# A change to a kernel

A Trainium2 kernel in Tile. Each change is traced through the code before it is run; then its result is given, and at the end why.

## The inputs

From the reference program:

~~~python
kernel_name = 'mk_hybrid_d2_jaxref_r8_1fa5bc'
~~~

The reference program's inputs, by name, type and shape:

~~~text
L0_attn_a_x: float32 [32, 256, 128]
L0_attn_a_ln_gamma: float32 [128]
L0_attn_a_ln_beta: float32 [128]
L0_attn_a_in_w_f: float32 [512, 128]
L0_attn_a_conv_w_f: float32 [256, 1, 4]
L0_attn_a_conv_b_f: float32 [256]
L0_attn_a_xp_w_f: float32 [40, 256]
L0_attn_a_dtp_w_f: float32 [256, 8]
L0_attn_a_dtp_b_f: float32 [256]
L0_attn_a_A_log_f: float32 [256, 16]
L0_attn_a_D_f: float32 [256]
L0_attn_a_out_w_f: float32 [128, 256]
L0_attn_a_in_w_b: float32 [512, 128]
L0_attn_a_conv_w_b: float32 [256, 1, 4]
L0_attn_a_conv_b_b: float32 [256]
L0_attn_a_xp_w_b: float32 [40, 256]
L0_attn_a_dtp_w_b: float32 [256, 8]
L0_attn_a_dtp_b_b: float32 [256]
L0_attn_a_A_log_b: float32 [256, 16]
L0_attn_a_D_b: float32 [256]
L0_attn_a_out_w_b: float32 [128, 256]
L0_attn_a_proj_w: float32 [128, 256]
L0_attn_a_proj_b: float32 [128]
L0_attn_b_A: float32 [128, 128]
L0_attn_b_B: float32 [128, 128]
L0_attn_b_C: float32 [128, 128]
L0_attn_b_gamma: float32 [128]
L0_attn_b_beta: float32 [128]
L0_ffn_dw_kernel: float32 [128, 1, 3]
L0_ffn_dw_bias: float32 [128]
L0_ffn_pw_w: float32 [128, 128]
L0_ffn_pw_b: float32 [128]
L0_ffn_router_w: float32 [8, 128]
L0_ffn_router_b: float32 [8]
L0_ffn_expert_w: float32 [8, 128, 128]
L0_ffn_expert_b: float32 [8, 128]
L0_ffn_out_w: float32 [128, 128]
L0_ffn_out_b: float32 [128]
L0_ffn_norm_w: float32 [128]
L0_ffn_ff_down_w: float32 [32, 128]
L0_ffn_ff_down_b: float32 [32]
L0_ffn_ff_up_w: float32 [128, 32]
L0_ffn_ff_up_b: float32 [128]
L1_attn_a_qkv_w: float32 [128, 384]
L1_attn_a_qkv_b: float32 [384]
L1_attn_a_rq_w: float32 [128, 32]
L1_attn_a_rq_b: float32 [32]
L1_attn_a_rkv_w: float32 [128, 64]
L1_attn_a_rkv_b: float32 [64]
L1_attn_a_rout_w: float32 [32, 128]
L1_attn_a_rout_b: float32 [128]
L1_attn_a_out_w: float32 [128, 128]
L1_attn_a_out_b: float32 [128]
L1_attn_a_gl_w: float32 [8, 1]
L1_attn_a_gr_w: float32 [8, 1]
L1_attn_b_Wq: float32 [128, 128]
L1_attn_b_Wk: float32 [128, 128]
L1_attn_b_Wv: float32 [128, 128]
L1_attn_b_Wo: float32 [128, 128]
L1_ffn_ln_gamma: float32 [128]
L1_ffn_ln_beta: float32 [128]
L1_ffn_router_w: float32 [128, 8]
L1_ffn_gate_up_w: float32 [8, 128, 1024]
L1_ffn_down_w: float32 [8, 512, 128]
L1_ffn_shared_gate_up_w: float32 [128, 256]
L1_ffn_shared_down_w: float32 [128, 128]
~~~

## The kernel

This version passes the check below. Parts that the changes do not touch are left out, as marked.

~~~python
# ... lines 1 to 4 stand in the diff
import concourse.bacc as bacc
import concourse.bass as bass
import concourse.tile as tile
from concourse import mybir
from concourse._compat import with_exitstack
# ... lines 10 to 15 stand in the diff
PSUM = bass.MemoryType.PSUM
P = 128
B, L = 32, 256
NT = B * L
CH = 512
NCH = NT // CH
DI, DS, DTR, DCONV = 256, 16, 8, 4
E = 8
# ... lines 24 to 29 stand in the diff
    first: Any
    second: Any
    window: bool
    own: int
class Packed:
    def __init__(self):
        self.parts, self.at, self.n = [], {}, 0
    def add(self, name, a):
        a = np.asarray(a)
        a = a.reshape(a.shape[0], -1)
        self.parts.append(a)
        self.at[name] = (self.n, a.shape[0], a.shape[1])
        self.n += a.shape[1]
    def array(self, rows):
        out = np.zeros((rows, self.n), np.float32)
        for (start, r, w), a in zip(self.at.values(), self.parts):
            out[:r, start : start + w] = a
        return out
    def view(self, t, name):
        start, r, w = self.at[name]
        return t[0:r, start : start + w]
# ... lines 51 to 60 left out
def pack_inputs(i):
    mam, com, att, row, taps = (Packed() for _ in range(5))
# ... lines 63 to 114 left out
    att.add("rout_b", col(i[p + "rout_b"]))
    att.add("aout", i[p + "out_w"])
    att.add("aout_b", col(i[p + "out_b"]))
    for n in ("gl", "gr"):
        g = np.zeros((H, HD, H, HD), np.float32)
        for h in range(H):
            g[h, :, h, :] = i[p + n + "_w"]
        att.add(n, g.reshape(P, P))
    p = "L1_attn_b_"
    swap = np.arange(P) ^ 1
    for n in ("Wq", "Wk"):
        for x in range(2):
            att.add(f"{n}{x}", spaced(i[p + n].T, x))
            att.add(f"{n}s{x}", spaced(i[p + n][swap].T, x))
    att.add("Wv", i[p + "Wv"].T)
    att.add("Wo", i[p + "Wo"].T)
    p = "L1_ffn_"
    att.add("f1_g", col(i[p + "ln_gamma"]))
    att.add("f1_b", col(i[p + "ln_beta"]))
# ... lines 134 to 141 stand in the diff
    c.add("ident", np.eye(P, dtype=np.float32))
    c.add("center", np.eye(P, dtype=np.float32) - np.float32(1.0 / P))
    c.add("mean", np.full((P, 1), 1.0 / P, np.float32))
    c.add("mhalf", np.full((P, 8), -0.5, np.float32))
    c.add("states", (np.arange(P)[:, None] % 32 == np.arange(32)[None]).astype(np.float32))
    c1 = Packed()
    c1.add("rev", np.tile(np.arange(E, 0, -1, dtype=np.float32), (P, 4)))
    feat = np.arange(P)
    par = (feat[:, None] // 16) % 2 == np.arange(2)[None]
    c1.add("par", par.astype(np.float32))
    c1.add("ninth", (feat[:, None] % 16 == HD).astype(np.float32))
    for x in range(2):
        pk, dn = np.zeros((2, 8, 16, H, HD), np.float32)
        for h in range(8):
            pk[h, :HD, 8 * x + h, :] = np.eye(HD)
# ... lines 157 to 162 stand in the diff
        for j in range(2):
            h = 2 * pr + j
            rv[j * NLAT : (j + 1) * NLAT, pr, h * HD : (h + 1) * HD] = 1.0
    c1.add("rvmask", rv)
    half = HD // 2
    inv = np.float32(10000.0) ** (-np.arange(half, dtype=np.float32) * np.float32(2.0) / np.float32(HD))
    ang = (np.arange(L, dtype=np.float32)[:, None] * inv[None]).astype(np.float32)
    at = (feat % HD) // 2
    used = (feat % 16 < HD)[:, None]
    cos = np.cos(ang)[:, at].T * used
    sin = np.sin(ang)[:, at].T * np.where(feat % 2 == 0, -1.0, 1.0)[:, None] * used
    c1.add("cosq", cos * SCALE)
    c1.add("sinq", sin * SCALE)
    c1.add("cosk", cos)
    c1.add("sink", sin)
    q = np.arange(P)[:, None]
    k = np.arange(L)[None]
# ... lines 180 to 182 left out
    first = (k < q)[:, :P]
    window = (k < q1) & (k >= q1 - P) & (k >= 1)
    lat = np.arange(NLAT)[None]
    masks = np.concatenate(
        [
            np.eye(P),
            add_mask(first, 4),
# ... lines 190 to 195 left out
        axis=1,
    ).astype(ml_dtypes.bfloat16)
    return c, c1, masks
@with_exitstack
def hybrid_kernel(ctx: ExitStack, tc, x_d, out_d, d, packs):
    nc = tc.nc
    mam, com, att, row, tap, cst, cst1 = (packs[k] for k in ("mam", "com", "att", "row", "tap", "cst", "cst1"))
# ... lines 203 to 209 stand in the diff
        nc.sync.dma_start(xs[c], x_d[:, c * CH : (c + 1) * CH])
    nc.scalar.dma_start(row_t, d["row"].partition_broadcast(P))
    late_t = {}
# ... lines 213 to 219 stand in the diff
    ident = K("ident")
    def two(ap):
        return ap.rearrange("p (b t) -> p b t", b=2)
    def spread_rstd(pool, ps, sq, eps):
        vps = ps.tile([P, CH], F32, tag="m", name="vps")
        for t in range(4):
            nc.tensor.matmul(vps[:, t : t + 1], sq[:, t * P : (t + 1) * P], K("mean"), start=True, stop=True)
        var = pool.tile([P, 4], F32, tag="ln_var", name="var")
        nc.vector.tensor_scalar_add(var, vps[:, 0:4], eps)
        rstd = pool.tile([P, 4], F32, tag="ln_rstd", name="rstd")
        nc.gpsimd.tensor_tensor(rstd, var, K("mhalf")[:, 0:4], ALU.pow)
        rb = ps.tile([P, CH], F32, tag="m", name="rb")
        for t in range(4):
            nc.tensor.matmul(
                rb[:, t * P : (t + 1) * P], rstd[:, t : t + 1].to_broadcast([P, P]), ident, start=True, stop=True
            )
        return rb
    def norm(pool, ps, src):
        cps = ps.tile([P, CH], F32, tag="m", name="cps")
        nc.tensor.matmul(cps, K("center"), src, start=True, stop=True)
        sq = pool.tile([P, CH], F32, tag="ln_sq", name="sq")
        nc.scalar.activation(sq, cps, AF.Square)
        xc = pool.tile([P, CH], F32, tag="ln_xc", name="xc")
        nc.scalar.copy(xc, cps)
        return xc, spread_rstd(pool, ps, sq, 1e-5)
    def layernorm_steps(pool, ps, src, out):
        cps = ps.tile([P, CH], F32, tag="m", name="cps")
        nc.tensor.matmul(cps, K("center"), src, start=True, stop=True)
        sq = pool.tile([P, CH], F32, tag="ln_sq", name="sq", bufs=1)
        nc.scalar.activation(sq, cps, AF.Square)
        xc = pool.tile([P, CH], F32, tag="ln_xc", name="xc", bufs=1)
        nc.scalar.copy(xc, cps)
        yield
        vps = ps.tile([P, CH], F32, tag="m", name="vps")
        for t in range(4):
            nc.tensor.matmul(vps[:, t : t + 1], sq[:, t * P : (t + 1) * P], K("mean"), start=True, stop=True)
        var = pool.tile([P, 4], F32, tag="ln_var", name="var")
        nc.vector.tensor_scalar_add(var, vps[:, 0:4], 1e-5)
        rstd = pool.tile([P, 4], F32, tag="ln_rstd", name="rstd")
        nc.gpsimd.tensor_tensor(rstd, var, K("mhalf")[:, 0:4], ALU.pow)
# ... lines 260 to 268 stand in the diff
        xc, rb = norm(pool, ps, src)
        nc.vector.tensor_mul(out, xc, rb)
    def pipeline(make, every, count=NCH):
        active, c, n = [], 0, 0
        while c < count or active:
            if c < count and n % every == 0:
                active.append(make(c))
                c += 1
            n += 1
            for g in list(active):
                if next(g, "end") == "end":
                    active.remove(g)
    with ExitStack() as ph:
# ... lines 282 to 288 stand in the diff
        with tc.tile_pool(name="mtap", bufs=1) as tp, tc.tile_pool(name="mprep", bufs=2, space=PSUM) as pp:
            tap_t = tp.tile([P, tap.n], F32, name="tap_t")
            nc.scalar.dma_start(tap_t, d["tap"].partition_broadcast(P))
            for k, s in enumerate("fb"):
                wconv[s] = wp.tile([P, DCONV, DI], F32, name="wconv" + s)
                at, _, w = tap.at[s]
                taps = tap_t[:, at : at + w].rearrange("p (j c) -> p j c", j=DCONV)
# ... lines 296 to 299 left out
                A[s] = wp.tile([P, 32], F32, name="A" + s)
                nc.vector.tensor_scalar_mul(A[s], ea, -1.0)
                wout[s] = wp.tile([P, 2, P], F32, name="wout" + s)
                skip[s] = wp.tile([P, 2, P], F32, name="skip" + s)
                pw = M("proj").rearrange("p (h o) -> p h o", h=2)[:, k, :]
                for h in range(2):
                    wps = pp.tile([P, CH], F32, tag="w", name="wps")
                    nc.tensor.matmul(wps[:, 0:P], M("out" + s)[:, h * P : (h + 1) * P], pw, start=True, stop=True)
                    nc.vector.tensor_copy(wout[s][:, h, :], wps[:, 0:P])
                    nc.vector.tensor_scalar_mul(skip[s][:, h, :], ident, M("D" + s)[:, h : h + 1])
        PAD = DCONV - 1
        NX = DTR + 2 * DS
        p2 = ph.enter_context(tc.tile_pool(name="m2", bufs=2))
        ps = ph.enter_context(tc.tile_pool(name="mps", bufs=2, space=PSUM))
# ... lines 314 to 321 left out
        def unit(k):
            c, s = k // 2, "fb"[k % 2]
            x, xnp = xs[c], xpad[c % 2]
            if s == "f":
                cps = ps.tile([P, CH], F32, tag="m", name="cps")
                nc.tensor.matmul(cps, K("center"), x, start=True, stop=True)
                sq = p2.tile([P, CH], F32, tag="ln_sq", name="sq", bufs=1)
                nc.scalar.activation(sq, cps, AF.Square)
                xc = p2.tile([P, CH], F32, tag="ln_xc", name="xc", bufs=1)
                nc.scalar.copy(xc, cps)
                yield
                vps = ps.tile([P, CH], F32, tag="m", name="vps")
                for t in range(4):
                    nc.tensor.matmul(vps[:, t : t + 1], sq[:, t * P : (t + 1) * P], K("mean"), start=True, stop=True)
                var = p2.tile([P, 8], F32, tag="ln_var", name="var")
                nc.vector.tensor_scalar_add(var[:, 0:4], vps[:, 0:4], 1e-5)
                nc.vector.tensor_scalar(var[:, 4:8], vps[:, 0:4], 1.0 + 1e-5, 1e-10, ALU.mult, ALU.add)
                rstd = p2.tile([P, 8], F32, tag="ln_rstd", name="rstd")
                nc.gpsimd.tensor_tensor(rstd, var, K("mhalf"), ALU.pow)
                yield
                rb = ps.tile([P, CH], F32, tag="m", name="rb")
                for t in range(4):
                    nc.tensor.transpose(rb[:, t * P : (t + 1) * P], rstd[:, t : t + 1].to_broadcast([P, P]), ident)
                xin = p2.tile([P, CH], F32, tag="xin", name="xin", bufs=1)
# ... lines 346 to 348 left out
                rb = ps.tile([P, CH], F32, tag="m", name="rb")
# ... lines 350 to 353 left out
                xg = p2.tile([P, CH], F32, tag="xin", name="xg", bufs=1)
# ... lines 355 to 362 left out
            for h in range(2):
                ips = ps.tile([P, CH], F32, tag="m", name="ips")
                for j in range(DCONV):
                    at = j if s == "f" else 2 * PAD - j
# ... lines 367 to 389 left out
            for h in range(2):
                tps = ps.tile([P, CH], F32, tag="m", name="tps")
                nc.tensor.matmul(tps, M("dtp" + s)[:, h * P : (h + 1) * P], xdbl[0:DTR, :], start=True, stop=True)
                bias = M("dtp_b" + s)[:, h : h + 1]
# ... lines 394 to 403 left out
            for h in range(2):
                lg = p2.tile([P, CH], F32, tag=f"lg{h}", name="lg", bufs=1)
# ... lines 406 to 440 left out
                    t = p2.tile([P, 4, CH], F32, tag="wide" + n, name="wide" + n)
# ... lines 442 to 445 left out
            wide = [load(0)]
            for _ in range(8):
                yield
            for h in range(2):
# ... lines 450 to 452 left out
                yps = ps.tile([P, CH], F32, tag="y", name="yps")
                nc.tensor.matmul(yps, skip[s][:, h, :], act[:, h, :], start=True, stop=False, skip_group_check=True)
                for g in range(4):
                    prods = []
                    for k in range(4):
                        dA = ps.tile([P, CH], F32, tag="dA", name="dA")
                        at = 16 * h + 4 * g + k
# ... lines 460 to 476 left out
                    for k in range(4):
                        nc.tensor.matmul(
                            yps[32 * k : 32 * k + 32, :],
                            K("states"),
# ... lines 481 to 488 left out
                nc.vector.tensor_mul(yg, yps, gate[:, h, :])
                outs[s, h] = yg
            yield
            if s == "b":
                ops = ps.tile([P, CH], F32, tag="m", name="ops")
                for n, (q, h) in enumerate((q, h) for q in "fb" for h in range(2)):
                    nc.tensor.matmul(ops, wout[q][:, h, :], outs[q, h], start=(n == 0), stop=(n == 3))
                nc.vector.scalar_tensor_tensor(x, ops, M("proj_b"), x, ALU.add, ALU.add)
# ... lines 497 to 508 stand in the diff
    rqbs = late.tile([32, 1], F32, name="rqbs")
    with tc.tile_pool(name="prep", bufs=1, space=PSUM) as pp:
        for j in range(3):
            nc.vector.tensor_scalar_mul(pwf[:, j, :], W("pw"), W("dw")[:, j : j + 1])
# ... lines 513 to 516 left out
    def route(pool, ps, src, weight, bias):
        lps = ps.tile([P, CH], F32, tag="m", name="lps")
        for t in range(4):
            nc.tensor.matmul(
                lps[:, t * E : (t + 1) * E], src[:, t * P : (t + 1) * P], weight, start=True, stop=True
            )
        def new(tag, shape=(P, 4, E)):
            return pool.tile(list(shape), F32, tag="rt_" + tag, name="rt_" + tag)
        def wide(ap):
            return ap.unsqueeze(2).to_broadcast([P, 4, E])
        rev = K("rev").rearrange("p (t e) -> p t e", t=4)
        l3 = lps[:, 0 : 4 * E].rearrange("p (t e) -> p t e", t=4)
        lg = new("lg")
        if bias is None:
            nc.vector.tensor_copy(lg, l3)
        else:
            nc.vector.tensor_add(lg, l3, bias.unsqueeze(1).to_broadcast([P, 4, E]))
        def best(v, tag):
            top = new("top" + tag, (P, 4))
            nc.vector.tensor_reduce(top, v, AX.X, ALU.max)
            eq = new("eq" + tag)
            nc.vector.tensor_tensor(eq, v, wide(top), ALU.is_equal)
            nc.vector.tensor_mul(eq, eq, rev)
            first = new("first" + tag, (P, 4))
            nc.vector.tensor_reduce(first, eq, AX.X, ALU.max)
            one = new("one" + tag)
            nc.vector.tensor_tensor(one, eq, wide(first), ALU.is_equal)
            return top, one
        top1, one1 = best(lg, "1")
        rest = new("rest")
        nc.vector.scalar_tensor_tensor(rest, one1, -3.0e38, lg, ALU.mult, ALU.add)
        top2, one2 = best(rest, "2")
        gap = new("gap", (P, 4))
        nc.vector.tensor_sub(gap, top2, top1)
        th = new("th", (P, 4))
        nc.scalar.activation(th, gap, AF.Tanh, scale=0.5)
        w1, w2 = new("w1", (P, 4)), new("w2", (P, 4))
        nc.vector.tensor_scalar(w1, th, -0.5, 0.5, ALU.mult, ALU.add)
        nc.vector.tensor_scalar(w2, th, 0.5, 0.5, ALU.mult, ALU.add)
        nc.vector.tensor_mul(one1, one1, wide(w1))
        nc.vector.tensor_mul(one2, one2, wide(w2))
        rw = new("rw")
        nc.vector.tensor_add(rw, one1, one2)
        return rw
    def spread_weight(ps, rw, e, bufs):
        wps = ps.tile([P, CH], F32, tag="w", name="wps", bufs=bufs)
        for t in range(4):
            nc.tensor.matmul(
                wps[:, t * P : (t + 1) * P], rw[:, t, e : e + 1].to_broadcast([P, P]), ident, start=True, stop=True
            )
        return wps
    def l0_ffn():
        with ExitStack() as ph:
            p2 = ph.enter_context(tc.tile_pool(name="f0", bufs=2))
            p3 = ph.enter_context(tc.tile_pool(name="f0b", bufs=3))
            ps = ph.enter_context(tc.tile_pool(name="f0ps", bufs=2, space=PSUM))
            exp_w = W("exp_w").rearrange("p (e o) -> p e o", e=E)
            for c in range(NCH):
# ... lines 575 to 577 left out
                xin = xp[:, :, 2 : L + 2]
                xc, rb = norm(p2, ps, x)
                nc.vector.tensor_mul(xin, two(xc), two(rb))
                cps = ps.tile([P, CH], F32, tag="e", name="cps")
# ... lines 582 to 586 left out
                rw = route(p2, ps, x1, W("rt0"), R("rt0_b"))
                comb = p2.tile([P, CH], F32, tag="comb", name="comb")
                for e in range(E):
# ... lines 590 to 593 left out
                    wps = spread_weight(ps, rw, e, 2)
# ... lines 595 to 603 left out
                sq = p2.tile([P, CH], F32, tag="ln_sq", name="sq")
                nc.scalar.activation(sq, t, AF.Square)
                rr = spread_rstd(p2, ps, sq, 1e-6)
                hh = p2.tile([P, CH], F32, tag="hh", name="hh")
# ... lines 608 to 616 left out
    def rnn():
        with ExitStack() as ph:
            p1 = ph.enter_context(tc.tile_pool(name="r1", bufs=1))
            p2 = ph.enter_context(tc.tile_pool(name="r2", bufs=2))
            ps = ph.enter_context(tc.tile_pool(name="rps", bufs=2, space=PSUM))
            xin = p1.tile([P, B, L], F32, name="xin")
# ... lines 623 to 674 left out
    def attend(pools, qT, kT, kb, values, nms, masks, out):
        p2, p3, ps = pools
# ... lines 677 to 799 left out
        last = None
        for x in range(2):
# ... lines 802 to 817 left out
            last = (x, av, end_of(step), e1)
# ... lines 819 to 824 left out
        rden = p2.tile([P, CH], F32, tag="rden", name="rden", bufs=1)
# ... lines 826 to 832 left out
    def attention_buffers(pool):
        vbs, nms = [], []
        for n in range(8):
            v = pool.tile([P, H, 32], F32, name=f"vb{n}")
            nc.gpsimd.memset(v, 0.0)
            pair = v.rearrange("p (g i) f -> p g (i f)", i=2)
# ... lines 839 to 841 left out
        for n in range(4):
            m = pool.tile([P, 2 * P], F32, name=f"nm{n}")
            nc.gpsimd.memset(m, 0.0)
            nms.append(m)
        def of(c):
            k = 4 * (c % 2)
            return [vbs[k : k + 2], vbs[k + 2 : k + 4]], [nms[0:2], nms[2:4]]
        return of
    def project_values(ps, src, weight, bias, vb):
        for j in range(2):
            vps = ps.tile([P, CH], F32, tag="m", name="vps")
            nc.tensor.matmul(vps[:, 0:P], src[:, j * P : (j + 1) * P], weight, start=True, stop=True)
            flat = vb[j].rearrange("p h f -> p (h f)")
            diag = bass.AP(flat.tensor, flat.offset, [list(flat.ap[0]), [64, 8], [48, 2], [1, HD]])
            v3 = vps[:, 0:P].rearrange("p (g i f) -> p g i f", g=8, i=2)
            if bias is None:
                nc.vector.tensor_copy(diag, v3)
            else:
                nc.vector.tensor_add(diag, v3, bias.rearrange("p (g i f) -> p g i f", g=8, i=2))
    mo = P
# ... lines 862 to 868 stand in the diff
            p3 = ph.enter_context(tc.tile_pool(name="a3", bufs=2))
            ps = ph.enter_context(tc.tile_pool(name="aps", bufs=2, space=PSUM))
            buffers = attention_buffers(p1)
            bq, bk = p1.tile([P, 2], F32, name="bq"), p1.tile([P, 2], F32, name="bk")
            for y in range(2):
                nc.vector.tensor_scalar_mul(bq[:, y : y + 1], W(f"abq{y}"), SCALE)
                nc.vector.tensor_add(bk[:, y : y + 1], W(f"abk{y}"), K("ninth"))
            def latents(xin, lat):
                pool4 = p2.tile([P, 2 * NLAT], F32, tag="pool4", name="pool4")
                nc.vector.tensor_reduce(pool4, xin.rearrange("p (l f) -> p l f", f=4), AX.X, ALU.add)
                pool8 = p2.tile([P, 2, 2, NLAT], F32, tag="pool8", name="pool8")
                nc.gpsimd.tensor_copy(
                    pool8, pool4.rearrange("p (b l) -> p b l", b=2).unsqueeze(2).to_broadcast([P, 2, 2, NLAT])
                )
                rps = ps.tile([P, CH], F32, tag="m", name="rps")
                nc.tensor.matmul(rps[0:32, :], W("rq"), xin, start=True, stop=True)
                rq = p2.tile([32, CH], F32, tag="rq", name="rq", bufs=1)
                nc.scalar.activation(rq, rps[0:32, :], AF.Identity, bias=rqbs, scale=SCALE)
# ... lines 887 to 901 left out
                for b in range(2):
                    vps = ps.tile([P, CH], F32, tag="m", name="vps")
# ... lines 904 to 949 left out
                for b in range(2):
                    tps = ps.tile([P, 2, L], F32, tag="m", name="tps")
                    for j in range(2):
                        for a in range(2):
                            g = j * LH + 2 * a
                            nc.tensor.transpose(
                                tps[:, a, j * P : (j + 1) * P],
                                prs[b][:, g : g + 2, :].rearrange("p g l -> p (g l)"),
                                ident,
                            )
                    pt = p2.tile([P, 2, L], F32, tag="lpt", name="pt")
                    nc.scalar.copy(pt, tps)
                    pts.append(pt)
                    yield
                lps = ps.tile([P, CH], F32, tag="m", name="lps")
                for b in range(2):
                    for a in range(2):
                        nc.tensor.matmul(
                            lps[0:32, b * L : (b + 1) * L],
# ... lines 969 to 971 left out
                            stop=(a == 1),
                        )
                nc.scalar.copy(lat, lps[0:32, :])
                nc.gpsimd.memset(two(lat)[:, :, 0:4], 0.0)
# ... lines 976 to 982 stand in the diff
                    for n, full, bias in (("q", qT, bq), ("k", kT, bk)):
                        pps = ps.tile([P, CH], F32, tag="m", name="pps")
                        nc.tensor.matmul(pps, W(f"a{n}{y}"), xin, start=True, stop=True)
                        t = p2.tile([P, CH], F32, tag=f"{n}T{y}", name=f"{n}T{y}", bufs=2 if n == "q" else 3)
                        nc.scalar.activation(
                            t, pps, AF.Identity, bias=bias[:, y : y + 1], scale=SCALE if n == "q" else 1.0
                        )
                        full.append(t)
                        if n == "k":
                            kb.append(by_parity(p2, t, f"kb{y}", 1))
# ... lines 993 to 995 left out
                side = latents(xin, lat)
                vbs, nms = buffers(c)
                def values(b):
                    project_values(ps, xin[:, b * L : (b + 1) * L], W("wv"), R("bv"), vbs[b])
                    return vbs[b]
                for k, _ in enumerate(attend((p2, p3, ps), qT, kT, kb, values, nms, masks_a, local)):
# ... lines 1002 to 1004 left out
                for _ in side:
# ... lines 1006 to 1009 left out
                rem = p2.tile([P, CH], F32, tag="rem", name="rem", bufs=1)
                nc.scalar.activation(rem, rps, AF.Identity, bias=W("rout_b"))
                yield
# ... lines 1013 to 1019 stand in the diff
                nc.vector.tensor_scalar(gt, gt, 0.5, 0.5, ALU.mult, ALU.add)
                nc.vector.tensor_mul(gt, gt, local)
                nc.vector.tensor_add(gt, gt, rem)
                yield
                ops = ps.tile([P, CH], F32, tag="m", name="ops")
# ... lines 1025 to 1032 stand in the diff
            p3 = ph.enter_context(tc.tile_pool(name="c3", bufs=2))
            ps = ph.enter_context(tc.tile_pool(name="cps", bufs=2, space=PSUM))
# ... lines 1035 to 1041 stand in the diff
                    for n in "qk":
                        t = p2.tile([P, CH], F32, tag=f"rot{n}{y}", name=f"rot{n}{y}", bufs=2 if n == "q" else 3)
                        u = p2.tile([P, CH], F32, tag="rot2", name="u")
                        for w, tab, dst in ((f"W{n}{y}", "cos" + n, t), (f"W{n}s{y}", "sin" + n, u)):
                            rps = ps.tile([P, CH], F32, tag="m", name="rps")
                            nc.tensor.matmul(rps, W(w), xin, start=True, stop=True)
                            nc.vector.tensor_mul(two(dst), two(rps), K(tab).unsqueeze(1).to_broadcast([P, 2, L]))
                        if n == "q":
                            nc.gpsimd.tensor_add(t, t, u)
                        else:
                            nc.vector.scalar_tensor_tensor(t, u, K("ninth"), t, ALU.add, ALU.add)
                            kb.append(by_parity(p2, t, f"kb{y}", 1))
                        rot[n, y] = t
                        yield
                o = p2.tile([P, CH], F32, tag="o", name="o")
                vbs, nms = buffers(c)
                def values(b):
                    project_values(ps, xin[:, b * L : (b + 1) * L], W("Wv"), None, vbs[b])
                    return vbs[b]
                yield from attend(
                    (p2, p3, ps), *([rot[n, y] for y in range(2)] for n in "qk"), kb, values, nms, masks_b, o
                )
                ops = ps.tile([P, CH], F32, tag="m", name="ops")
# ... lines 1065 to 1128 stand in the diff
    cst, cst1, masks = shape_constants()
    arrays = {
        "x": np.ascontiguousarray(i["L0_attn_a_x"].reshape(NT, P).T),
        "mam": mam.array(P),
        "com": com.array(P),
        "att": att.array(P),
        "gu": gu,
        "dn": dn,
        "row": row.array(1),
# ... lines 1138 to 1140 left out
        "masks": np.ascontiguousarray(masks),
    }
    nc = bacc.Bacc("TRN2", target_bir_lowering=False, num_devices=1)
    d = {
        n: nc.dram_tensor(f"in_{n}", a.shape, BF16 if n == "masks" else F32, kind="ExternalInput").ap()
# ... lines 1146 to 1154 left out
~~~

## The check

Each version is built for the chip and then run in the instruction-level simulator with its race detector on. The run must end, and the outputs must be finite and agree with the reference within bounds. A version can fail by a data race, a semaphore race, a deadlock, NaN or inf, wrong values, a read of memory that it has not written, or a refusal by the build. The simulator fills memory that was never written with NaN and refuses most reads of bytes that still belong to an earlier tile. Tile gives a tile its slot at its first write; tiles of one tag take their slots in the order in which the code first writes them, while other ready work may be reordered; a deadlock over slots is found when the kernel is built.

## Change 1, to the kernel above

~~~diff
--- before.py
+++ after.py
@@ -1,4 +1,4 @@
-from contextlib import ExitStack
+from contextlib import ExitStack, nullcontext
 from typing import Any, NamedTuple
 import ml_dtypes
 import numpy as np
@@ -10,6 +10,8 @@
 from concourse.bass_utils import run_bass_kernel_spmd
 F32 = mybir.dt.float32
 BF16 = mybir.dt.bfloat16
+I32 = mybir.dt.int32
+U32 = mybir.dt.uint32
 AF = mybir.ActivationFunctionType
 ALU = mybir.AluOpType
 AX = mybir.AxisListType
@@ -24,6 +26,10 @@
 H, HD = 16, 8
 LH, NLAT = 4, 64
 FF = 512
+ROWS = NT
+BLK = 512
+NBLK = 2 * NT // BLK + E - 1
+SPARE = E * ROWS + (E - 1) * BLK
 NEG = -1.0e30
 SCALE = float(1.0 / np.sqrt(HD))
 class Masks(NamedTuple):
@@ -134,8 +140,8 @@
     att.add("rt1", i[p + "router_w"])
     att.add("sgu", i[p + "shared_gate_up_w"])
     att.add("sdn", i[p + "shared_down_w"])
-    gu = np.ascontiguousarray(i[p + "gate_up_w"].transpose(1, 0, 2))
-    dn = np.ascontiguousarray(i[p + "down_w"].reshape(E, FF // P, P, P).transpose(2, 0, 1, 3))
+    gu = np.ascontiguousarray(i[p + "gate_up_w"])
+    dn = np.ascontiguousarray(i[p + "down_w"].reshape(E, FF // P, P, P).transpose(0, 2, 1, 3))
     return mam, com, att, row, taps, gu, dn
 def shape_constants():
     c = Packed()
@@ -157,6 +163,12 @@
             dn[h, HD, 8 * x + h, :] = 1.0
         c1.add(f"pack{x}", pk.reshape(P, P))
         c1.add(f"den{x}", dn.reshape(P, P))
+    c1.add("earlier", (np.arange(P)[:, None] < np.arange(P)[None]).astype(np.float32))
+    c1.add("ones", np.ones((P, P), np.float32))
+    c1.add("region", np.tile(np.arange(E, dtype=np.float32) * ROWS, (P, 1)))
+    c1.add("filled", np.arange(0, NT, BLK, dtype=np.float32)[None])
+    c1.add("upto", (np.arange(E)[None] <= np.arange(E)[:, None]).astype(np.float32).reshape(1, -1))
+    c1.add("block", np.arange(NBLK, dtype=np.float32)[None])
     c1.add("lheads", (np.arange(32)[:, None] // HD == np.arange(LH)[None]).astype(np.float32))
     rv = np.zeros((P, 2, 32), np.float32)
     for pr in range(2):
@@ -203,7 +215,6 @@
     keep = ctx.enter_context(tc.tile_pool(name="keep", bufs=1))
     xs = [keep.tile([P, CH], F32, name=f"x{c}") for c in range(NCH)]
     cst_t = keep.tile([P, cst.n], F32, name="cst_t")
-    com_t = keep.tile([P, com.n], F32, name="com_t")
     row_t = keep.tile([P, row.n], F32, name="row_t")
     nc.sync.dma_start(cst_t, d["cst"])
     for c in range(NCH):
@@ -213,7 +224,7 @@
     def K(name):
         return cst.view(cst_t, name) if name in cst.at else cst1.view(late_t["cst1"], name)
     def W(name):
-        return com.view(com_t, name) if name in com.at else att.view(late_t["att"], name)
+        return com.view(late_t["com"], name) if name in com.at else att.view(late_t["att"], name)
     def R(name):
         s, _, w = row.at[name]
         return row_t[:, s : s + w]
@@ -260,9 +271,7 @@
         yield
         rb = ps.tile([P, CH], F32, tag="m", name="rb")
         for t in range(4):
-            nc.tensor.matmul(
-                rb[:, t * P : (t + 1) * P], rstd[:, t : t + 1].to_broadcast([P, P]), ident, start=True, stop=True
-            )
+            nc.tensor.transpose(rb[:, t * P : (t + 1) * P], rstd[:, t : t + 1].to_broadcast([P, P]), ident)
         nc.vector.tensor_mul(out, xc, rb)
         yield
     def layernorm(pool, ps, src, out):
@@ -282,7 +291,6 @@
         wp = ph.enter_context(tc.tile_pool(name="mw", bufs=1))
         mam_t = wp.tile([P, mam.n], F32, name="mam_t")
         nc.scalar.dma_start(mam_t, d["mam"])
-        nc.gpsimd.dma_start(com_t, d["com"])
         def M(name):
             return mam.view(mam_t, name)
         wconv, wout, A, skip = {}, {}, {}, {}
@@ -497,12 +505,26 @@
                 yield
         pipeline(unit, 16, 2 * NCH)
     late = ctx.enter_context(tc.tile_pool(name="late", bufs=1))
+    routes = ctx.enter_context(tc.tile_pool(name="routes", bufs=1))
+    rows_pool = ctx.enter_context(tc.tile_pool(name="rows", bufs=1, space=bass.MemoryType.DRAM))
+    rows_in = rows_pool.tile([SPARE, P], F32, name="rows_in")
+    rows_out = rows_pool.tile([SPARE, P], F32, name="rows_out")
     late_t["cst1"] = late.tile([P, cst1.n], F32, name="cst1_t")
     late_t["att"] = late.tile([P, att.n], F32, name="att_t")
     mask_t = late.tile([P, d["masks"].shape[1]], BF16, name="mask_t")
     nc.sync.dma_start(late_t["cst1"], d["cst1"])
     nc.sync.dma_start(late_t["att"], d["att"])
     nc.sync.dma_start(mask_t, d["masks"])
+    early = ctx.enter_context(ExitStack())
+    ep = early.enter_context(tc.tile_pool(name="early", bufs=1))
+    late_t["com"] = ep.tile([P, com.n], F32, name="com_t")
+    nc.scalar.dma_start(late_t["com"], d["com"])
+    n = SPARE // 15
+    zero = ep.tile([P, n], F32, name="zero")
+    nc.gpsimd.memset(zero, 0.0)
+    for k in range(15):
+        for rows in (rows_in, rows_out):
+            nc.sync.dma_start(rows[k * n : (k + 1) * n, :].rearrange("(p r) f -> p (r f)", p=P), zero)
     identb = mask_t[:, 0:P]
     pwf = late.tile([P, 3, P], F32, name="pwf")
     pwb = late.tile([P, 1], F32, name="pwb")
@@ -862,7 +884,237 @@
     m_first, m_window, m_causal, m_lat = (mask_t[:, mo + n * 512 : mo + (n + 1) * 512] for n in range(4))
     masks_a = Masks(m_first, m_window, True, 0)
     masks_b = Masks(m_causal, mask_t[:, mo + 4 * 512 : mo + 5 * 512], False, 1)
-    def l1_attn_a():
+    def l1_ffn(n_ffn):
+        share = routes.tile([P, NCH, 8], F32, name=f"share{n_ffn}")
+        slot = routes.tile([P, NCH, 8], U32, name=f"slot{n_ffn}")
+        taken = routes.tile([P, E], F32, name=f"taken{n_ffn}")
+        nc.vector.tensor_copy(taken, K("region"))
+        sent, stored = f"sent{n_ffn}", f"stored{n_ffn}"
+        written = {sent: [], stored: []}
+        def apart(i, group, reason):
+            tc.declare_no_dep(i.ins, group=group, reason=reason)
+            tc.add_to_no_dep_group(group, i.ins)
+            written[group].append(i)
+        def after_all(i, group):
+            data = mybir.DependencyInfo(mybir.DependencyClass.Sync, mybir.DependencyReason.DATA)
+            for w in written[group]:
+                tc.add_manual_dep(i.ins, w.ins.name, data, reason="it reads what any of them wrote")
+        def swiglu(g_ps, u_ps, s, hh):
+            nc.vector.tensor_scalar(s, g_ps, -10.0, 10.0, ALU.max, ALU.min)
+            nc.scalar.activation(s, s, AF.Silu)
+            nc.vector.tensor_mul(hh, s, u_ps)
+        def send(c, pool, ps):
+            x = xs[c]
+            def new(tag, shape=(P, 4, E)):
+                return pool.tile(list(shape), F32, tag="rt_" + tag, name="rt_" + tag, bufs=1)
+            def wide(ap):
+                return ap.unsqueeze(2).to_broadcast([P, 4, E])
+            rev = K("rev").rearrange("p (t e) -> p t e", t=4)
+            def best(v, tag):
+                top = new("top" + tag, (P, 4))
+                nc.vector.tensor_reduce(top, v, AX.X, ALU.max)
+                eq = new("eq" + tag)
+                nc.vector.tensor_tensor(eq, v, wide(top), ALU.is_equal)
+                nc.vector.tensor_mul(eq, eq, rev)
+                first = new("first" + tag, (P, 4))
+                nc.vector.tensor_reduce(first, eq, AX.X, ALU.max)
+                one = new("one" + tag)
+                nc.vector.tensor_tensor(one, eq, wide(first), ALU.is_equal)
+                return top, one
+            cps = ps.tile([P, CH], F32, tag="m", name="cps")
+            nc.tensor.matmul(cps, K("center"), x, start=True, stop=True)
+            sq = pool.tile([P, CH], F32, tag="rt_a", name="sq", bufs=1)
+            nc.scalar.activation(sq, cps, AF.Square)
+            xc = pool.tile([P, CH], F32, tag="rt_b", name="xc", bufs=1)
+            nc.scalar.copy(xc, cps)
+            yield
+            vps = ps.tile([P, CH], F32, tag="m", name="vps")
+            for t in range(4):
+                nc.tensor.matmul(vps[:, t : t + 1], sq[:, t * P : (t + 1) * P], K("mean"), start=True, stop=True)
+            var = new("var", (P, 4))
+            nc.vector.tensor_scalar(var, vps[:, 0:4], 1.0 + 1e-5, 1e-10, ALU.mult, ALU.add)
+            rstd = new("rstd", (P, 4))
+            nc.gpsimd.tensor_tensor(rstd, var, K("mhalf")[:, 0:4], ALU.pow)
+            yield
+            rb = ps.tile([P, CH], F32, tag="m", name="rb")
+            for t in range(4):
+                nc.tensor.transpose(rb[:, t * P : (t + 1) * P], rstd[:, t : t + 1].to_broadcast([P, P]), ident)
+            xn = pool.tile([P, CH], F32, tag="rt_a", name="xn", bufs=1)
+            nc.vector.scalar_tensor_tensor(xn, xc, W("f1_g"), rb, ALU.mult, ALU.mult)
+            nc.scalar.activation(xn, xn, AF.Identity, bias=W("f1_b"))
+            yield
+            lps = ps.tile([P, CH], F32, tag="m", name="lps")
+            for t in range(4):
+                nc.tensor.matmul(
+                    lps[:, t * E : (t + 1) * E], xn[:, t * P : (t + 1) * P], W("rt1"), start=True, stop=True
+                )
+            lg = new("lg")
+            nc.vector.tensor_copy(lg, lps[:, 0 : 4 * E].rearrange("p (t e) -> p t e", t=4))
+            tps = ps.tile([P, 4, P], F32, tag="m", name="tps")
+            for t in range(4):
+                nc.tensor.transpose(tps[:, t, :], xn[:, t * P : (t + 1) * P], ident)
+            xt = pool.tile([P, 4, P], F32, tag="rt_b", name="xt", bufs=1)
+            nc.scalar.copy(xt, tps)
+            yield
+            g_ps = ps.tile([P, CH], F32, tag="m", name="g_ps")
+            nc.tensor.matmul(g_ps, W("sgu")[:, 0:P], xn, start=True, stop=True)
+            u_ps = ps.tile([P, CH], F32, tag="m", name="u_ps")
+            nc.tensor.matmul(u_ps, W("sgu")[:, P : 2 * P], xn, start=True, stop=True)
+            hh = pool.tile([P, CH], F32, tag="rt_s", name="hh", bufs=1)
+            swiglu(g_ps, u_ps, hh, hh)
+            top1, one1 = best(lg, "1")
+            yield
+            acc = ps.tile([P, CH], F32, tag="m", name="acc")
+            nc.tensor.matmul(acc, W("sdn"), hh, start=True, stop=True)
+            nc.vector.tensor_add(x, x, acc)
+            rest = new("rest")
+            nc.vector.scalar_tensor_tensor(rest, one1, -3.0e38, lg, ALU.mult, ALU.add)
+            top2, one2 = best(rest, "2")
+            gap = new("gap", (P, 4))
+            nc.vector.tensor_sub(gap, top2, top1)
+            th = new("th", (P, 4))
+            nc.scalar.activation(th, gap, AF.Tanh, scale=0.5)
+            nc.vector.tensor_scalar(share[:, c, 0:4], th, -0.5, 0.5, ALU.mult, ALU.add)
+            nc.vector.tensor_scalar(share[:, c, 4:8], th, 0.5, 0.5, ALU.mult, ALU.add)
+            sel, pre = new("sel", (P, 5, E)), new("pre", (P, 5, E))
+            nc.gpsimd.memset(sel[:, 4, :], 0.0)
+            nc.gpsimd.memset(pre[:, 0, :], 0.0)
+            nc.vector.tensor_add(sel[:, 0:4, :], one1, one2)
+            for t in range(4):
+                nc.vector.tensor_add(pre[:, t + 1, :], pre[:, t, :], sel[:, t, :])
+            yield
+            nps = ps.tile([P, CH], F32, tag="m", name="nps")
+            nc.tensor.matmul(nps[:, 0 : 5 * E], K("earlier"), sel.rearrange("p t e -> p (t e)"), start=True, stop=False)
+            nc.tensor.matmul(nps[:, 0 : 5 * E], K("ones"), pre.rearrange("p t e -> p (t e)"), start=False, stop=True)
+            n3 = nps[:, 0 : 5 * E].rearrange("p (t e) -> p t e", t=5)
+            at = new("at")
+            nc.vector.tensor_add(at, n3[:, 0:4, :], taken.unsqueeze(1).to_broadcast([P, 4, E]))
+            nc.vector.tensor_add(taken, taken, n3[:, 4, :])
+            row = new("row", (P, 8))
+            for k, one in enumerate((one1, one2)):
+                nc.vector.tensor_mul(one, one, at)
+                nc.vector.tensor_reduce(row[:, 4 * k : 4 * k + 4], one, AX.X, ALU.add)
+            nc.vector.tensor_copy(slot[:, c, :], row)
+            yield
+            for t in range(4):
+                for k in range(2):
+                    i = nc.gpsimd.indirect_dma_start(
+                        rows_in[:, :],
+                        bass.IndirectOffsetOnAxis(ap=slot[:, c, 4 * k + t : 4 * k + t + 1], axis=0),
+                        xt[:, t, :],
+                        None,
+                    )
+                    apart(i, sent, "each pair of token and expert has a row of its own")
+            yield
+        def blocks():
+            with ExitStack() as ph:
+                p1 = ph.enter_context(tc.tile_pool(name="g1", bufs=1))
+                p2 = ph.enter_context(tc.tile_pool(name="g2", bufs=2))
+                p3 = ph.enter_context(tc.tile_pool(name="g3", bufs=3))
+                ps = ph.enter_context(tc.tile_pool(name="gps", bufs=2, space=PSUM))
+                def line(name, n):
+                    return p1.tile([1, n], F32, name=name)
+                count, nb, cum, eb, done = line("count", E), line("nb", E), line("cum", E), line("eb", NBLK), line("done", NBLK)
+                big = line("big", max(E * NBLK, E * NT // BLK))
+                nc.vector.tensor_sub(count, taken[0:1, :], K("region")[0:1, :])
+                def table(rows, cols):
+                    return big[:, 0 : rows * cols].rearrange("p (a b) -> p a b", a=rows)
+                def down(ap, cols):
+                    return ap.unsqueeze(2).to_broadcast([1, ap.shape[1], cols])
+                def across(ap, rows):
+                    return ap.unsqueeze(1).to_broadcast([1, rows, ap.shape[1]])
+                t = table(E, NT // BLK)
+                nc.vector.tensor_tensor(t, down(count, NT // BLK), across(K("filled"), E), ALU.is_gt)
+                nc.vector.tensor_reduce(nb, t, AX.X, ALU.add)
+                t = table(E, E)
+                nc.vector.tensor_mul(t, across(nb, E), K("upto").rearrange("p (a b) -> p a b", a=E))
+                nc.vector.tensor_reduce(cum, t, AX.X, ALU.add)
+                t = table(NBLK, E)
+                nc.vector.tensor_tensor(t, down(K("block"), E), across(cum, NBLK), ALU.is_ge)
+                nc.vector.tensor_reduce(eb, t, AX.X, ALU.add)
+                nc.vector.tensor_mul(t, t, across(nb, NBLK))
+                nc.vector.tensor_reduce(done, t, AX.X, ALU.add)
+                nc.vector.tensor_sub(done, K("block"), done)
+                nc.vector.tensor_scalar_mul(done, done, float(BLK))
+                first = p1.tile([1, NBLK], I32, name="first")
+                nc.vector.scalar_tensor_tensor(done, eb, float(ROWS), done, ALU.mult, ALU.add)
+                nc.vector.tensor_copy(first, done)
+                which = p1.tile([1, NBLK], I32, name="which")
+                nc.vector.tensor_scalar_min(eb, eb, float(E - 1))
+                nc.vector.tensor_copy(which, eb)
+                loaded = []
+                def block(n):
+                    with tc.issue_after(loaded[-1].ins) if loaded else nullcontext():
+                        e = nc.sync.value_load(which[0:1, n : n + 1], min_val=0, max_val=E - 1)
+                        r = nc.sync.value_load(first[0:1, n : n + 1], min_val=0, max_val=SPARE - BLK)
+                    gu = p3.tile([P, 2 * FF], F32, tag="gu", name="gu")
+                    nc.sync.dma_start(gu.unsqueeze(1), d["gu"][bass.ds(e, 1), :, :].rearrange("e p f -> p e f"))
+                    dn = p3.tile([P, FF // P, P], F32, tag="dn", name="dn")
+                    nc.sync.dma_start(
+                        dn.rearrange("p k o -> p (k o)").unsqueeze(1),
+                        d["dn"][bass.ds(e, 1), :, :, :].rearrange("e p k o -> p e (k o)"),
+                    )
+                    xr = p3.tile([P, 4, P], F32, tag="xr", name="xr")
+                    loaded.append(nc.sync.dma_start(xr, rows_in[bass.ds(r, BLK), :].rearrange("(t p) f -> p t f", p=P)))
+                    after_all(loaded[-1], sent)
+                    yield
+                    yield
+                    xps = ps.tile([P, CH], F32, tag="m", name="xps")
+                    for t in range(4):
+                        nc.tensor.transpose(xps[:, t * P : (t + 1) * P], xr[:, t, :], ident)
+                    xb = p2.tile([P, CH], F32, tag="xb", name="xb")
+                    nc.scalar.copy(xb, xps)
+                    yield
+                    hh = p2.tile([P, FF // P, CH], F32, tag="hh", name="hh")
+                    for k in range(FF // P):
+                        g_ps = ps.tile([P, CH], F32, tag="g", name="g_ps")
+                        nc.tensor.matmul(g_ps, gu[:, k * P : (k + 1) * P], xb, start=True, stop=True)
+                        u_ps = ps.tile([P, CH], F32, tag="u", name="u_ps")
+                        nc.tensor.matmul(u_ps, gu[:, FF + k * P : FF + (k + 1) * P], xb, start=True, stop=True)
+                        s = p3.tile([P, CH], F32, tag="s", name="s")
+                        swiglu(g_ps, u_ps, s, hh[:, k, :])
+                        yield
+                    yield
+                    yps = ps.tile([P, 4, P], F32, tag="y", name="yps")
+                    for t in range(4):
+                        for k in range(FF // P):
+                            nc.tensor.matmul(
+                                yps[:, t, :],
+                                hh[:, k, t * P : (t + 1) * P],
+                                dn[:, k, :],
+                                start=(k == 0),
+                                stop=(k == FF // P - 1),
+                            )
+                    y = p2.tile([P, 4, P], F32, tag="y", name="y")
+                    nc.vector.tensor_copy(y, yps)
+                    i = nc.sync.dma_start(rows_out[bass.ds(r, BLK), :].rearrange("(t p) f -> p t f", p=P), y)
+                    apart(i, stored, "blocks stand on rows of their own")
+                    yield
+                pipeline(block, 4, NBLK)
+        def fetch(c, pool, ps, at_once, bufs):
+            x = xs[c]
+            ys = pool.tile([P, 8, P], F32, tag="ys", name="ys", bufs=bufs)
+            for k in range(8):
+                i = nc.gpsimd.indirect_dma_start(
+                    ys[:, k, :],
+                    None,
+                    rows_out[:, :],
+                    bass.IndirectOffsetOnAxis(ap=slot[:, c, k : k + 1], axis=0),
+                )
+                after_all(i, stored)
+                if k % at_once == at_once - 1:
+                    yield
+            for _ in range(3):
+                yield
+            nc.vector.tensor_mul(ys, ys, share[:, c, :].unsqueeze(2).to_broadcast([P, 8, P]))
+            nc.vector.tensor_add(ys[:, 0:4, :], ys[:, 0:4, :], ys[:, 4:8, :])
+            tps = ps.tile([P, CH], F32, tag="m", name="tps")
+            for t in range(4):
+                nc.tensor.transpose(tps[:, t * P : (t + 1) * P], ys[:, t, :], ident)
+            nc.vector.tensor_add(x, x, tps)
+            yield
+        return send, blocks, fetch
+    def l1_attn_a(send):
         with ExitStack() as ph:
             p1 = ph.enter_context(tc.tile_pool(name="a1", bufs=1))
             p2 = ph.enter_context(tc.tile_pool(name="a2", bufs=2))
@@ -976,7 +1228,7 @@
                 yield
             def chunk(c):
                 x = xs[c]
-                xin = p2.tile([P, CH], F32, tag="xin", name="xin", bufs=3)
+                xin = p2.tile([P, CH], F32, tag="xin", name="xin", bufs=2)
                 yield from layernorm_steps(p2, ps, x, xin)
                 qT, kT, kb = [], [], []
                 for y in range(2):
@@ -1013,7 +1265,7 @@
                 gps = ps.tile([P, CH], F32, tag="m", name="gps")
                 nc.tensor.matmul(gps, W("gl"), local, start=True, stop=False)
                 nc.tensor.matmul(gps, W("gr"), rem, start=False, stop=True)
-                gt = p2.tile([P, CH], F32, tag="gt", name="gt", bufs=1)
+                gt = p2.tile([P, CH], F32, tag="rden", name="gt", bufs=1)
                 nc.scalar.activation(gt, gps, AF.Tanh, scale=0.5)
                 nc.gpsimd.tensor_sub(local, local, rem)
                 yield
@@ -1025,8 +1277,9 @@
                 nc.tensor.matmul(ops, W("aout"), gt, start=True, stop=True)
                 nc.vector.scalar_tensor_tensor(x, ops, W("aout_b"), x, ALU.add, ALU.add)
                 yield
+                yield from send(c, p2, ps)
             pipeline(chunk, 16)
-    def l1_attn_b():
+    def l1_attn_b(fetch, send):
         with ExitStack() as ph:
             p1 = ph.enter_context(tc.tile_pool(name="c1", bufs=1))
             p2 = ph.enter_context(tc.tile_pool(name="c2", bufs=2))
@@ -1035,7 +1288,8 @@
             buffers = attention_buffers(p1)
             def chunk(c):
                 x = xs[c]
-                xin = p2.tile([P, CH], F32, tag="xin", name="xin", bufs=3)
+                yield from fetch(c, p2, ps, 2, 2)
+                xin = p2.tile([P, CH], F32, tag="xin", name="xin", bufs=2)
                 yield from layernorm_steps(p2, ps, x, xin)
                 rot, kb = {}, []
                 for y in range(2):
@@ -1065,64 +1319,23 @@
                 nc.tensor.matmul(ops, W("Wo"), o, start=True, stop=True)
                 nc.vector.tensor_add(x, x, ops)
                 yield
+                yield from send(c, p2, ps)
             pipeline(chunk, 16)
-    def l1_ffn(last):
-        with ExitStack() as ph:
-            p2 = ph.enter_context(tc.tile_pool(name="g2", bufs=2))
-            p3 = ph.enter_context(tc.tile_pool(name="g3", bufs=3))
-            ps = ph.enter_context(tc.tile_pool(name="gps", bufs=2, space=PSUM))
-            wp = ph.enter_context(tc.tile_pool(name="gw", bufs=1))
-            gu, dn = [], []
-            for e in range(E):
-                gu.append(wp.tile([P, 2 * FF], F32, name=f"gu{e}"))
-                dn.append(wp.tile([P, FF // P, P], F32, name=f"dn{e}"))
-                nc.sync.dma_start(gu[e], d["gu"][:, e, :])
-                nc.sync.dma_start(dn[e], d["dn"][:, e, :, :])
-            for c in range(NCH):
-                x = xs[c]
-                xin = p2.tile([P, CH], F32, tag="xin", name="xin")
-                layernorm(p2, ps, x, xin)
-                xc, rb = norm(p2, ps, xin)
-                xn = p2.tile([P, CH], F32, tag="xn", name="xn")
-                nc.vector.scalar_tensor_tensor(xn, xc, W("f1_g"), rb, ALU.mult, ALU.mult)
-                nc.vector.tensor_scalar_add(xn, xn, W("f1_b"))
-                rw = route(p2, ps, xn, W("rt1"), None)
-                acc = ps.tile([P, CH], F32, tag="acc", name="acc", bufs=1)
-                def block(wg, wu, wd, xu, start, stop):
-                    g_ps = ps.tile([P, CH], F32, tag="g", name="g_ps")
-                    nc.tensor.matmul(g_ps, wg, xn, start=True, stop=True)
-                    u_ps = ps.tile([P, CH], F32, tag="u", name="u_ps")
-                    nc.tensor.matmul(u_ps, wu, xu, start=True, stop=True)
-                    s = p3.tile([P, CH], F32, tag="s", name="s")
-                    nc.vector.tensor_scalar(s, g_ps, -10.0, 10.0, ALU.max, ALU.min)
-                    nc.scalar.activation(s, s, AF.Silu)
-                    hh = p3.tile([P, CH], F32, tag="hh", name="hh")
-                    nc.vector.tensor_mul(hh, s, u_ps)
-                    nc.tensor.matmul(acc, wd, hh, start=start, stop=stop)
-                block(W("sgu")[:, 0:P], W("sgu")[:, P : 2 * P], W("sdn"), xn, True, False)
-                for e in range(E):
-                    wps = spread_weight(ps, rw, e, 1)
-                    xu = p2.tile([P, CH], F32, tag="xu", name="xu")
-                    nc.vector.tensor_mul(xu, xn, wps)
-                    for k in range(FF // P):
-                        block(
-                            gu[e][:, k * P : (k + 1) * P],
-                            gu[e][:, FF + k * P : FF + (k + 1) * P],
-                            dn[e][:, k, :],
-                            xu,
-                            False,
-                            e == E - 1 and k == FF // P - 1,
-                        )
-                nc.vector.tensor_add(x, x, acc)
-                if last:
-                    nc.sync.dma_start(out_d[:, c * CH : (c + 1) * CH], x)
     l0_ffn()
     rnn()
     l0_ffn()
-    l1_attn_a()
-    l1_ffn(False)
-    l1_attn_b()
-    l1_ffn(True)
+    early.close()
+    send0, blocks0, fetch0 = l1_ffn(0)
+    send1, blocks1, fetch1 = l1_ffn(1)
+    l1_attn_a(send0)
+    blocks0()
+    l1_attn_b(fetch0, send1)
+    blocks1()
+    with tc.tile_pool(name="last", bufs=3) as p, tc.tile_pool(name="lastps", bufs=2, space=PSUM) as ps:
+        def leave(c):
+            yield from fetch1(c, p, ps, 8, 3)
+            nc.sync.dma_start(out_d[:, c * CH : (c + 1) * CH], xs[c])
+        pipeline(leave, 1)
 def kernel(**inputs):
     i = {k: np.asarray(v) for k, v in inputs.items()}
     mam, com, att, row, tap, gu, dn = pack_inputs(i)
~~~

### Trace

1. The hunks, in order.
   - Imports, I32, U32, and constants: BLK=512, NBLK=32+7=39, SPARE=65536+3584=69120.
   - `gu`/`dn` host layouts become expert-first; `cst1` gains `earlier`, `ones`, `region`, `filled`, `upto`, `block`.
   - `com_t` leaves `keep`; `layernorm_steps` uses transposes for `rb`.
   - New pools `routes`, `rows` (DRAM), `early` (com and `zero`), with 30 zero-fill DMAs.
   - New `l1_ffn` gives `send`, `blocks`, `fetch`, with scatter and gather through `rows_in`/`rows_out`.
   - Attention: `xin` bufs 3 to 2, `gt` shares tag `rden`, send/fetch are added; the dense FFN goes; the tail writes `out_d`.

2. Zero fill. n=69120//15=4608 rows; 4608*128/128=4608 floats per partition, the width of `zero` (18432 bytes). k=0 covers rows 0..4607, k=7 covers 32256..36863, k=14 covers 64512..69119. Each row of both tensors is written, from a memset tile, so padding rows are finite.

3. `com_t` moved. Are the bytes there before `W("pw")` reads them? `late_t["com"]` is assigned and loaded just before `pwf` is computed. `early.close()` follows the last `l0_ffn()`. The printed L1 names (`rq`, `wv`, `f1_g`, `rt1`, `sgu`, `sdn`, `rout_b`) fit `att`, where several adds are printed; the complete `com` list is left out. Creating tiles in `late` while an inner pool is open has a precedent in form (`wp.tile` inside `tp`), and the close is last-in-first-out.

4. Transposed `rb`. Input [p,j]=rstd[p]; the transpose gives out[j,p]=rstd[p], the value the matmul with `ident` gave. fp32 in and fp32 out to PSUM, 128 columns each, 512 in one bank.

5. Double norm in `send`. r1=(v+e)^-1/2 and the second variance is v/(v+e); the product is (v(1+e)+e²)^-1/2. The code has `1.0 + 1e-5` and `1e-10`, which is that. Gamma and beta follow.

6. Ranks. `nps` = earlier^T·sel + ones^T·pre: the selected tokens before partition m in tile t, plus all in tiles before t. `pre` index 0 is zero, t=0 fills 1, t=3 fills 4; `sel[4]` is zero, so slice 4 is the chunk total. Both matmuls cover the same 40 columns, start then stop, in one bank. `at` reads `taken` before `taken` is updated. Values stay below 2^24, so U32 conversion is exact. Slot 4k+t pairs with share 4k+t: w1 in 0:4 and w2 in 4:8.

7. Can two rows coincide? Region e starts at 8192e and holds at most 8192 tokens, because top two are distinct experts. The Trainium skill's DMA page warns that scatter indices must be unique within one DMA; the 128 indices of one scatter are distinct by rank or region.

8. `send` tags with bufs=1. `rt_a`: sq, then xn after vps has read sq. `rt_b`: xc, then xt; xc is last read in making xn. xt is read by the eight scatters at the end. `send` takes 8 yields and chunks start 16 apart, so code positions of chunks c and c+1 do not interleave on these tags. `swiglu(…, hh, hh)` is in place elementwise.

9. Block tables. nb[e] counts 0,512,…,7680 below count: ceil(count/512). cum sums b<=a. eb counts finished experts; done gives the block number within the expert. Block 0 with nb[0]>0 gives row 0. A middle block of expert 3 gives 3*8192+512j. The sum of nb is between 32 and 39, so block 38 is at most spare number 6: 65536+3072=68608=SPARE-BLK, inside `max_val`. Spare blocks have eb=8, clamped to 7 for `which` only after `done` used eb. The `big` table needs 312 floats and has 312.

10. Block operands. `gu` source [1,128,1024] rearranged to [128,1,1024] matches `gu.unsqueeze(1)`; `dn` likewise [128,1,512]. PSUM tags m,g,u,y times two are 8 banks of 8, and the attention pool is closed. yps: four groups in one bank, each closed before the next starts. The skill's PSUM page says start clears bits, not data, so closed groups stay. Weighting after the down projection is equal, as the original scaled only the up input, which is linear.

11. Does `apart` drop a needed order? Scatters in group `sent0` skip edges only with each other; `written` keeps all 128, and `after_all` ties each `xr` load to them. The last load, block 38, gets them too. The stores are handled alike: 39 edges on each gather. DRAM writes do not complete in issue order by the DMA page, so the explicit list matters, and it is complete since `send` for all chunks is traced before `blocks0()`, and blocks before `fetch0`.

12. Reuse in the second FFN. `sent1` scatters write `rows_in` after the first FFN's loads: those loads feed the stores, which every gather of `fetch0` waits for, and send1(c) follows fetch0(c) through x. So every scatter is behind all 39 loads by data. Stores of `blocks1` overwrite `rows_out`, read by `fetch0`: each block load waits on all 128 `sent1` scatters, which depend through x on all gathers. Zero fills are ordinary accesses outside the groups; that the later group members too stay behind them is likely, not shown.

13. Slots in `blocks`. A block lasts 9 yields and starts every 4: load2 at step 8, store0 at step 8, load3 at step 12. gu(3) needs gu(0), last read by step 6; dn(0) is last read by step 8. With three buffers no load stands before the use that frees it. `issue_after` chains register loads behind the previous load, which needs nothing later on SP.

14. `xin` at two buffers: can chunk c+2 write while c still must read? That needs a lifetime above 32 steps. `qT`, written a few steps later, already has two buffers in the attend; xin's last printed reads are `values(b)` inside it and, in `l1_attn_a`, the first step of `latents`. Attend's yields are left out, so this is only likely. `gt` on `rden`: rden(c+1) comes 16 steps after rden(c), gt(c) spans about two yields after attend. The omitted tail of `side` is not visible.

15. Tail. leave(c) gathers at step c and consumes at step c+4; ys(c+3) needs the slot of ys(c). The multiply, add and transposes of c wait for c's own gathers, not for those of c+3, so the slot comes free after them; no cycle. The transposed sum has features on partitions, matching x.

16. Space. Attention gains about 8 KiB of `ys`, 6 KiB of `rt_a/b/s`, some small tiles and about 3 KiB of constants and routes; it loses `com_t`, one `xin` and `gt`. The total cannot be formed. The FFN loses 48 KiB of resident weights.

17. Weighing. No printed line gives a certain fault. The riskiest new access is the dynamic load of `rows_in` after unordered scatters, closed by `after_all(loaded[-1], sent)`. The remaining risk is a slot cycle on `xin` or `rden`, or space. The forecast is a pass.

Verdict before the run: it passes the check (chance of passing: 75 in 100).

### Result

The version passed the check. It also gave the right result on a Trainium2 chip.

## Why change 1 passed

A near version deadlocked:

~~~text
DeadlockException: Deadlock detected!
Tile share_21522 (needed by I-35154, InstTensorScalarPtr from kernel.py::977) is waiting for a slot of tag 'share' (without tag= or offset=, a tile's tag is its name) of pool 'routes' (bufs=1); all of that tag's slots are held by share_21518.
Tile rt_sel_36210 (needed by I-36212, InstMemset from kernel.py::980) is waiting for a slot of tag 'rt_sel' (without tag= or offset=, a tile's tag is its name) of pool 'c2' (bufs=1); all of that tag's slots are held by rt_sel_35683.
[cut]
~~~

From that version to this one:

~~~diff
--- before.py
+++ after.py
@@ -886,7 +886,7 @@
     masks_b = Masks(m_causal, mask_t[:, mo + 4 * 512 : mo + 5 * 512], False, 1)
     def l1_ffn(n_ffn):
-        share = routes.tile([P, NCH, 8], F32, name="share")
-        slot = routes.tile([P, NCH, 8], U32, name="slot")
-        taken = routes.tile([P, E], F32, name="taken")
+        share = routes.tile([P, NCH, 8], F32, name=f"share{n_ffn}")
+        slot = routes.tile([P, NCH, 8], U32, name=f"slot{n_ffn}")
+        taken = routes.tile([P, E], F32, name=f"taken{n_ffn}")
         nc.vector.tensor_copy(taken, K("region"))
         sent, stored = f"sent{n_ffn}", f"stored{n_ffn}"
~~~

The easiest place to break was the lifetime of the routing tables across the two FFNs. Both `l1_ffn(0)` and `l1_ffn(1)` allocate in `routes`, which has `bufs=1`. By the message, a tile without `tag=` or `offset=` has its name as its tag. `name=f"share{n_ffn}"`, and the same for `slot` and `taken`, therefore give each FFN its own slots.

The near version used `name="share"`. Its message says that the second share tile waits for the slot held by the first. `l1_attn_b` runs `fetch(c, …)` and then `send(c, …)` for each chunk. So `send1` of chunk 0 writes `share[:, c, 0:4]` while `fetch0` of chunk 15 still has to read the first table.

That last fetch comes after work that itself needs the blocked sends to go on. The second printed wait, for `rt_sel` with `bufs=1` in `c2`, fits: a later send's memset waits for a tile that an earlier send has not released. Which chunks these are is likely, not named, and the message is cut.

The slot table has the same overlap. The first `taken` is last read in `blocks0()`, and the second is first written by the `tensor_copy` in `l1_ffn(1)`, which stands earlier in the code, so these two overlap as well. Renaming only some of the three is not run.

The trace in hindsight. The forecast was right, but no step decided this risk. Step 1 noted the `routes` pool, and no later step examined its names or slots. Step 17's "The remaining risk is a slot cycle on `xin` or `rden`, or space" names no tag of `routes`. The distinct names remove that risk here, but the trace never said so, and `share` was a tag that deadlocked in the near version.

Step 16's "about 3 KiB of constants and routes" is low: 383 floats are 1532 bytes, and two sets of tables are 2112, so 3644 bytes.

Steps 11 and 12 close the scatter and store order soundly, apart from step 12's guess about zero fills. Step 14 rested on left-out lines of `attend`. The build settles its slot doubts and the space doubt of step 16.

To carry over. When a function that allocates from a `bufs=1` pool is called twice, check whether its tiles share a tag through their names, and whether the first tile's last read comes after the second's first write in code order.
